# Row-paired projection and output matmuls, per-head q loads through DRAM, and a reworked context merge and reciprocal path, with new buffer counts

A Trainium2 kernel in Tile, reviewed for correctness before it was run.

## The reference

~~~python
import numpy as np
import jax
import jax.numpy as jnp
def _softmax(x, axis=-1):
    return jax.nn.softmax(x, axis=axis)
def _gelu(x):
    return jax.nn.gelu(x, approximate=True)
def _silu(x):
    return jax.nn.silu(x)
def _sigmoid(x):
    return jax.nn.sigmoid(x)
def _layernorm(x, axis=-1, eps=1e-05):
    m = jnp.mean(x, axis=axis, keepdims=True)
    v = jnp.var(x, axis=axis, keepdims=True)
    return (x - m) / jnp.sqrt(v + eps)
def _scatter_add(tgt, idx, src, axis=0):
    return tgt.at[idx].add(src)
def _segment_sum(src, seg, n):
    return jax.ops.segment_sum(src, seg, n)
kernel_name = 'mk_cond_resid_d1_seqx_r2_c37050'
def setup_inputs(seed: int=0):
    np.random.seed(seed)
    _w = jnp.asarray
    def _rec_inputs():
        import jax
        import jax.numpy as jnp
        _rk = jax.random.key(seed)
        x = 7.22e-05 + 1 * jax.random.normal(jax.random.fold_in(_rk, 1), (8, 512, 1024), jnp.float32)
        _lenS = 512 - jax.random.randint(jax.random.fold_in(_rk, 7), (8,), 0, max(1, 512 // 4) + 1, jnp.int32)
        _lenS2 = 512 - jax.random.randint(jax.random.fold_in(_rk, 8), (8,), 0, max(1, 512 // 4) + 1, jnp.int32)
        cond_2048 = jax.random.bernoulli(jax.random.fold_in(_rk, 11), 0.5063, (8, 1024)).astype(jnp.float32)
        return (x, cond_2048)
    x, cond_2048 = _rec_inputs()
    def _L0_cond_setup():
        import jax, jax.numpy as jnp
        import numpy as np
        NH = 8
        NEG = -1e+30
        key = jax.random.key(seed)
        k1, k2, k3, k4 = jax.random.split(key, 4)
        B, D, T = (4, 512, 1024)
        x = jax.random.normal(k1, (B, D, T), dtype=jnp.float32)
        mask = jax.random.randint(k2, (B, T), 0, 2).astype(jnp.float32)
        lim = float(np.sqrt(6.0 / (D + D)))
        Wq = jax.random.uniform(k3, (D, D), dtype=jnp.float32, minval=-lim, maxval=lim)
        Wo = jax.random.uniform(k4, (D, D), dtype=jnp.float32, minval=-lim, maxval=lim)
        return {'x': x, 'mask': mask, 'Wq': Wq, 'Wo': Wo}
    _L0_cond_all = _L0_cond_setup()
    _L0_cond_in = {k: v for k, v in _L0_cond_all.items() if k in ('Wq', 'Wo')}
    del _L0_cond_all
    return {'x': x, 'cond_2048': cond_2048, 'L0_cond_Wq': _L0_cond_in['Wq'], 'L0_cond_Wo': _L0_cond_in['Wo']}
def reference(x, cond_2048, L0_cond_Wq, L0_cond_Wo):
    import jax
    import jax.numpy as jnp
    def _L0_cond_ref(x, mask, Wq, Wo):
        import jax, jax.numpy as jnp
        import numpy as np
        NH = 8
        NEG = -1e+30
        B, D, T = x.shape
        dk = D // NH
        scale = 1.0 / jnp.sqrt(jnp.asarray(dk, x.dtype))
        xt = jnp.transpose(x, (0, 2, 1))
        q = xt @ Wq.T
        qh = q.reshape(B, T, NH, dk).transpose(0, 2, 1, 3)
        scores = scale * jnp.einsum('bhqd,bhkd->bhqk', qh, qh)
        cmask = mask[:, None, None, :]
        rmask = mask[:, None, :, None]
        logits = (scores * cmask + (1.0 - cmask) * NEG) * rmask
        attn = jax.nn.softmax(logits, axis=-1)
        ctx = jnp.einsum('bhqk,bhkd->bhqd', attn, qh)
        ctx = ctx.transpose(0, 2, 1, 3).reshape(B, T, D)
        out = ctx @ Wo.T
        return jnp.transpose(out, (0, 2, 1))
    x = x + _L0_cond_ref(x, cond_2048, L0_cond_Wq, L0_cond_Wo)
    return x
_drawn_inputs = setup_inputs
def setup_inputs(seed=0):
    import zlib
    import numpy as np
    out = dict(_drawn_inputs(seed))
    spreads = {}
    factors = {}
    for name, (base, spread) in spreads.items():
        noise = np.random.default_rng([zlib.crc32(name.encode()), seed]).standard_normal(out[name].shape)
        drawn = base * np.exp(spread * noise) if base else spread * noise
        out[name] = jnp.asarray(drawn.astype(out[name].dtype))
    for name, factor in factors.items():
        out[name] = (out[name] * factor).astype(out[name].dtype)
    return out
~~~

## The kernel before

This version passed the check below.

~~~python
import math
from collections import deque
from contextlib import ExitStack
import concourse.bass as bass
import concourse.tile as tile
from concourse import mybir
from concourse.masks import make_identity
from concourse._compat import with_exitstack
F32 = mybir.dt.float32
AF = mybir.ActivationFunctionType
ALU = mybir.AluOpType
PSUM = bass.MemoryType.PSUM
DRAM = bass.MemoryType.DRAM
NH = 8
NEG = -1e30
BIG = 3.0e38
Q = 32
@with_exitstack
def kernel_body(
    ctx: ExitStack,
    tc: tile.TileContext,
    x: bass.AP,
    mask: bass.AP,
    wq: bass.AP,
    wo: bass.AP,
    out: bass.AP,
):
    nc = tc.nc
    B, D, T = x.shape
    P = 128
    DK = D // NH
    SCALE = 1.0 / math.sqrt(DK)
    ND = D // P
    NT = T // P
    NB = 512
    NN = T // NB
    G = NB // P
    A = P // Q
    const = ctx.enter_context(tc.tile_pool(name="const", bufs=1))
    sb = ctx.enter_context(tc.tile_pool(name="sb", bufs=2))
    ps = ctx.enter_context(tc.tile_pool(name="ps", bufs=2, space=PSUM))
    dr = ctx.enter_context(tc.tile_pool(name="dr", bufs=2, space=DRAM))
    ident = const.tile([P, P], F32, name="ident")
    make_identity(nc, ident)
    wqT = const.tile([P, ND, D], F32, name="wqT")
    woT = const.tile([P, ND, D], F32, name="woT")
    def bank(name):
        return ps.tile([P, NB], F32, tag="t", name=name, bufs=4)
    xs, cqs, ncs, npens = {}, {}, {}, {}
    def load_batch(b):
        xs[b] = []
        for c in range(ND):
            xt = sb.tile([P, T], F32, tag="x", name=f"x_{b}_{c}", bufs=ND)
            nc.sync.dma_start(xt, x[b, c * P : (c + 1) * P, :])
            xs[b].append(xt)
    def load_mask(b):
        cq = sb.tile([P, NT], F32, tag="cq", name=f"cq_{b}")
        with nc.allow_non_contiguous_dma(reason="a column of the mask"):
            nc.sync.dma_start(cq, mask[b].rearrange("(t p) -> p t", p=P))
        n = sb.tile([P, NB], F32, tag="nc", name=f"nc_{b}")
        for r in range(2):
            nc.sync.dma_start(
                n[r * DK : (r + 1) * DK, :],
                mask[b, r * NB : (r + 1) * NB].partition_broadcast(DK),
            )
        nc.gpsimd.tensor_scalar(n, n, -SCALE, None, ALU.mult)
        npen = sb.tile([P, T], F32, tag="npen", name=f"npen_{b}")
        nc.sync.dma_start(npen, mask[b].partition_broadcast(P))
        nc.gpsimd.tensor_scalar(npen, npen, -1.0, NEG, ALU.add, ALU.mult)
        cqs[b], ncs[b], npens[b] = cq, n, npen
    def load_weights(w, nm):
        wn = sb.tile([P, ND, D], F32, tag="r", name=f"{nm}_n")
        nc.sync.dma_start(wn, w.rearrange("(c p) d -> p c d", p=P))
        return wn
    def turn_weights(wn, wT, nm):
        for dc in range(ND):
            pt = bank(f"{nm}_t{dc}")
            for ec in range(ND):
                nc.tensor.transpose(
                    pt[:, ec * P : (ec + 1) * P], wn[:, ec, dc * P : (dc + 1) * P], ident
                )
            if dc % 2:
                nc.scalar.copy(wT[:, dc, :], pt)
            else:
                nc.vector.tensor_copy(wT[:, dc, :], pt)
    q2s, k2s, v4s = {}, {}, {}
    def prep_tasks(b, pr):
        nm = f"{b}_{pr}"
        qT = sb.tile([P, T], F32, tag="qT", name=f"qT_{nm}", bufs=1)
        def project(n):
            cols = slice(n * NB, (n + 1) * NB)
            pq = bank(f"pq_{nm}_{n}")
            for dc in range(ND):
                nc.tensor.matmul(
                    pq,
                    wqT[:, dc, pr * P : (pr + 1) * P],
                    xs[b][dc][:, cols],
                    start=(dc == 0),
                    stop=(dc == ND - 1),
                )
            nc.scalar.copy(qT[:, cols], pq)
            if n < NN - 1:
                return
            for h in range(2):
                rows = slice(h * DK, (h + 1) * DK)
                q2 = sb.tile([P, T], F32, tag="q2", name=f"q2_{nm}_{h}", bufs=3)
                nc.sync.dma_start(q2[0:DK, :], qT[rows, :])
                nc.sync.dma_start(q2[DK:P, 0:NB], qT[rows, NB:T])
                nc.sync.dma_start(q2[DK:P, NB:T], qT[rows, 0:NB])
                k2 = sb.tile([P, NB], F32, tag="k2", name=f"k2_{nm}_{h}", bufs=3)
                nc.gpsimd.tensor_tensor(k2, q2[:, 0:NB], ncs[b], ALU.mult)
                q2s[b, pr, h], k2s[b, pr, h] = q2, k2
        def values():
            v = sb.tile([P, T], F32, tag="v", name=f"v_{nm}", bufs=1)
            nc.vector.transpose(
                v.rearrange("p (j b) -> p b j", j=Q), qT.rearrange("p (b j) -> p b j", j=Q)
            )
            vds[b, pr] = dr.tile([P, T], F32, tag="vd", name=f"vd_{nm}", bufs=3)
            nc.sync.dma_start(vds[b, pr], v)
        return [lambda n=n: project(n) for n in range(NN)] + [values]
    vds = {}
    def spread(b, pr, h):
        if (b, pr) not in vds:
            return
        v4 = sb.tile([P, DK, T // Q], F32, tag="v4", name=f"v4_{b}_{pr}_{h}", bufs=2)
        for a in range(A):
            nc.sync.dma_start(
                v4[a * Q : (a + 1) * Q, :, :].rearrange("i (d j) b -> i d (j b)", d=2),
                vds[b, pr][h * DK : (h + 1) * DK, :].rearrange("(d i) n -> i d n", i=Q),
            )
        v4s[b, pr, h] = v4
    es, rs, sums, ris, tes, rbs, cTs, avs = {}, {}, {}, {}, {}, {}, {}, {}
    def scores(u):
        b, pr, h, c = u
        nm = "%d_%d_%d_%d" % u
        q2, k2 = q2s[b, pr, h], k2s[b, pr, h]
        s = ps.tile([P, T], F32, tag="s", name=f"s_{nm}")
        for r in range(2):
            at = (c * P + r * NB) % T
            nc.tensor.matmul(
                s[:, r * NB : (r + 1) * NB],
                q2[r * DK : (r + 1) * DK, at : at + P],
                k2[r * DK : (r + 1) * DK, :],
                start=True,
                stop=True,
            )
        if c == 0:
            sums[b, pr, h] = sb.tile([P, NT], F32, tag="sum", name=f"sum_{nm}")
            rs[b, pr, h] = sb.tile([P, T // Q, NT, Q], F32, tag="r", name=f"r_{nm}")
        e = sb.tile([P, T], F32, tag="e", name=f"e_{nm}", bufs=4)
        least = sb.tile([P, 1], F32, tag="least", name=f"least_{nm}", bufs=4)
        nc.vector.tensor_tensor_reduce(
            e, s, npens[b], cqs[b][:, c : c + 1], BIG, ALU.add, ALU.min, least
        )
        nc.scalar.activation(
            e, e, AF.Exp, bias=least, scale=-1.0, accum_out=sums[b, pr, h][:, c : c + 1]
        )
        es[u] = e
    def turn(u):
        b, pr, h, c = u
        nc.vector.transpose(
            rs[b, pr, h][:, :, c, :], es.pop(u).rearrange("p (b j) -> p b j", j=Q)
        )
    def invert(head):
        ris[head] = sb.tile([P, NT], F32, tag="ri", name="ri_%d_%d_%d" % head)
        nc.vector.reciprocal(ris[head], sums.pop(head))
    def shares(head):
        b, pr, h = head
        nm = "%d_%d_%d" % head
        ri = ris.pop(head)
        pt = bank(f"pr_{nm}")
        nc.tensor.transpose(pt[:NT, :P], ri, ident)
        rt = sb.tile([NT, P], F32, tag="rt", name=f"rt_{nm}")
        nc.scalar.copy(rt, pt[:NT, :P])
        row = dr.tile([NT, P], F32, tag="row", name=f"row_{nm}")
        nc.sync.dma_start(row, rt)
        if h == 0:
            rbs[b, pr] = sb.tile([P, T], F32, tag="rb", name=f"rb_{nm}", bufs=1)
        nc.sync.dma_start(
            rbs[b, pr][h * DK : (h + 1) * DK, :],
            row.rearrange("t p -> (t p)").partition_broadcast(DK),
        )
    def attend(head, part):
        b, pr, h = head
        nm = "%d_%d_%d" % head
        v4, r = v4s[head], rs[head]
        if part == 0:
            avs[head] = [bank(f"av_{nm}_{a}") for a in range(A)]
        av = avs[head]
        for g in range(part * A // 2, (part + 1) * A // 2):
            for t in range(NT):
                m = t % 2
                for a in range(A):
                    nc.tensor.matmul(
                        av[a][m * DK : (m + 1) * DK, 0 : NT * Q],
                        v4[a * Q : (a + 1) * Q, :, A * t + g],
                        r[a * Q : (a + 1) * Q, A * t + g, :, :].rearrange("p c j -> p (c j)"),
                        start=(g == 0 and t < 2),
                        stop=(g == A - 1 and t >= NT - 2),
                    )
        if part == 0:
            return
        rows = slice(h * DK, (h + 1) * DK)
        if h == 0:
            tes[b, pr] = [
                sb.tile([P, NT, A, Q], F32, tag=f"te{m}", name=f"te{m}_{nm}", bufs=1)
                for m in range(2)
            ]
            cTs[b, pr] = [
                sb.tile([P, NB], F32, tag="cT", name=f"cT_{nm}_{n}", bufs=10) for n in range(NN)
            ]
        te = tes[b, pr]
        for a in range(A):
            for m in range(2):
                nc.scalar.copy(
                    te[m][rows, :, a, :],
                    av[a][m * DK : (m + 1) * DK, 0 : NT * Q].rearrange("p (c j) -> p c j", j=Q),
                )
        del avs[head], rs[head]
        flat = [te[m].rearrange("p c a j -> p (c a j)") for m in range(2)]
        for n in range(NN):
            cols = slice(n * NB, (n + 1) * NB)
            nc.gpsimd.tensor_tensor(
                flat[0][rows, cols], flat[0][rows, cols], flat[1][rows, cols], ALU.add
            )
            nc.gpsimd.tensor_tensor(
                cTs[b, pr][n][rows, :], flat[0][rows, cols], rbs[b, pr][rows, cols], ALU.mult
            )
        if h == 1 and pr == ND - 1:
            outs.extend(lambda ec=ec, n=n: output(b, ec, n) for n in range(NN) for ec in range(ND))
    def output(b, ec, n):
        nm = f"{b}_{ec}_{n}"
        cols = slice(n * NB, (n + 1) * NB)
        xr = sb.tile([P, NB], F32, tag="xr", name=f"xr_{nm}")
        nc.sync.dma_start(xr, x[b, ec * P : (ec + 1) * P, cols])
        po = bank(f"po_{nm}")
        for dc in range(ND):
            nc.tensor.matmul(
                po,
                woT[:, dc, ec * P : (ec + 1) * P],
                cTs[b, dc][n],
                start=(dc == 0),
                stop=(dc == ND - 1),
            )
        o = sb.tile([P, NB], F32, tag="o", name=f"o_{nm}")
        nc.scalar.copy(o, po)
        nc.gpsimd.tensor_tensor(o, o, xr, ALU.add)
        nc.gpsimd.dma_start(out[b, ec * P : (ec + 1) * P, cols], o)
    order = [(b, pr) for b in range(B) for pr in range(ND)]
    heads = [(b, pr, h) for b, pr in order for h in range(2)]
    preps, outs = deque(), deque()
    with tc.manual_schedule():
        wqn = load_weights(wq, "wq")
        load_batch(0)
        load_mask(0)
        won = load_weights(wo, "wo")
        turn_weights(wqn, wqT, "wq")
        for task in prep_tasks(*order[0]):
            task()
        for h in range(2):
            spread(*order[0], h)
        turn_weights(won, woT, "wo")
        last = None
        for i in range(len(heads) + 1):
            head = heads[i] if i < len(heads) else None
            before = heads[i - 1] if i else None
            if head:
                b, pr, h = head
                if h == 0:
                    nxt = order.index((b, pr)) + 1
                    if nxt < len(order):
                        preps.extend(prep_tasks(*order[nxt]))
                elif pr == ND - 2 and b + 1 < B:
                    load_batch(b + 1)
                    load_mask(b + 1)
            for s in range(NT // 2):
                for c in (2 * s, 2 * s + 1):
                    if head:
                        scores((*head, c))
                    if last:
                        turn(last)
                        if last[3] == NT - 1:
                            invert(last[:3])
                    last = (*head, c) if head else None
                if s in (1, 2) and before:
                    attend(before, s - 1)
                    if s == 2 and order.index(before[:2]) + 1 < len(order):
                        spread(*order[order.index(before[:2]) + 1], before[2])
                if s in (0, 3):
                    if preps:
                        preps.popleft()()
                    if outs and not (head and head[2] == 0):
                        outs.popleft()()
                if s == 0 and before:
                    shares(before)
        while outs:
            outs.popleft()()
_INS = ['x', 'cond_2048', 'L0_cond_Wq', 'L0_cond_Wo']
_OUTS = [((8, 512, 1024), 'float32')]
def kernel(**inputs):
    import numpy as _np
    import concourse.bacc as _bacc
    import concourse.tile as _tile
    from concourse import mybir as _mybir
    from concourse.bass_utils import run_bass_kernel_spmd as _run
    nc = _bacc.Bacc("TRN2", target_bir_lowering=False, num_devices=1)
    arrays, args = {}, []
    for name in _INS:
        a = _np.ascontiguousarray(inputs[name])
        arrays[f"in_{name}_dram"] = a
        args.append(nc.dram_tensor(f"in_{name}_dram", a.shape, _mybir.dt.from_np(a.dtype), kind="ExternalInput").ap())
    for i, (shape, dtype) in enumerate(_OUTS):
        dt = _mybir.dt.from_np(_np.dtype(dtype))
        args.append(nc.dram_tensor(f"out_{i}_dram", shape, dt, kind="ExternalOutput").ap())
    with _tile.TileContext(nc) as tc:
        kernel_body(tc, *args)
    r = _run(nc, [arrays], core_ids=[0])
    got = tuple(r.results[0][f"out_{i}_dram"] for i in range(len(_OUTS)))
    return got[0]
~~~

## The change

The projection and output matmuls are split into 64-row contractions, so that the two halves of T run side by side in the two row halves of the PE array; the turned weights are stored twice for this. The projected q goes to DRAM and each head's q2 and k2 are loaded one head ahead. The odd key groups' transposed probabilities are written with their query chunks rotated by four. The two partial contexts then merge with two half-swap DMAs and full 128-partition GpSimd operations. Reciprocals are turned with a 32x32 DVE transpose instead of a PE transpose, and several buffer counts are lowered to pay for the larger weights.

~~~diff
--- before.py
+++ after.py
@@ -33,32 +33,41 @@
     ND = D // P
     NT = T // P
     NB = 512
     NN = T // NB
+    NF = D // DK
+    W = NB // 2
     G = NB // P
     A = P // Q
     const = ctx.enter_context(tc.tile_pool(name="const", bufs=1))
     sb = ctx.enter_context(tc.tile_pool(name="sb", bufs=2))
     ps = ctx.enter_context(tc.tile_pool(name="ps", bufs=2, space=PSUM))
     dr = ctx.enter_context(tc.tile_pool(name="dr", bufs=2, space=DRAM))
     ident = const.tile([P, P], F32, name="ident")
     make_identity(nc, ident)
-    wqT = const.tile([P, ND, D], F32, name="wqT")
-    woT = const.tile([P, ND, D], F32, name="woT")
+    wqT = const.tile([P, NF, D], F32, name="wqT")
+    woT = const.tile([P, NF, D], F32, name="woT")
+    ris = [const.tile([P, Q], F32, name=f"ri_{i}") for i in range(2)]
+    for ri in ris:
+        nc.gpsimd.memset(ri, 1.0)
     def bank(name):
         return ps.tile([P, NB], F32, tag="t", name=name, bufs=4)
     xs, cqs, ncs, npens = {}, {}, {}, {}
     def load_batch(b):
         xs[b] = []
-        for c in range(ND):
-            xt = sb.tile([P, T], F32, tag="x", name=f"x_{b}_{c}", bufs=ND)
-            nc.sync.dma_start(xt, x[b, c * P : (c + 1) * P, :])
+        for c in range(NF):
+            xt = sb.tile([P, NB], F32, tag="x", name=f"x_{b}_{c}", bufs=NF)
+            for r in range(NN):
+                nc.sync.dma_start(
+                    xt[r * DK : (r + 1) * DK, :],
+                    x[b, c * DK : (c + 1) * DK, r * NB : (r + 1) * NB],
+                )
             xs[b].append(xt)
     def load_mask(b):
         cq = sb.tile([P, NT], F32, tag="cq", name=f"cq_{b}")
         with nc.allow_non_contiguous_dma(reason="a column of the mask"):
             nc.sync.dma_start(cq, mask[b].rearrange("(t p) -> p t", p=P))
-        n = sb.tile([P, NB], F32, tag="nc", name=f"nc_{b}")
+        n = sb.tile([P, NB], F32, tag="nc", name=f"nc_{b}", bufs=1)
         for r in range(2):
             nc.sync.dma_start(
                 n[r * DK : (r + 1) * DK, :],
                 mask[b, r * NB : (r + 1) * NB].partition_broadcast(DK),
@@ -78,47 +87,55 @@
             for ec in range(ND):
                 nc.tensor.transpose(
                     pt[:, ec * P : (ec + 1) * P], wn[:, ec, dc * P : (dc + 1) * P], ident
                 )
-            if dc % 2:
-                nc.scalar.copy(wT[:, dc, :], pt)
-            else:
-                nc.vector.tensor_copy(wT[:, dc, :], pt)
-    q2s, k2s, v4s = {}, {}, {}
+            for h in range(2):
+                for r in range(2):
+                    dst = wT[r * DK : (r + 1) * DK, 2 * dc + h, :]
+                    src = pt[h * DK : (h + 1) * DK, :]
+                    if r:
+                        nc.scalar.copy(dst, src)
+                    else:
+                        nc.vector.tensor_copy(dst, src)
+    qds, q2s, k2s, v4s = {}, {}, {}, {}
+    def load_head(b, pr, h):
+        q2 = sb.tile([P, T], F32, tag="q2", name=f"q2_{b}_{pr}_{h}")
+        k2 = sb.tile([P, NB], F32, tag="k2", name=f"k2_{b}_{pr}_{h}")
+        qd = qds[b, pr][h * DK : (h + 1) * DK, :]
+        nc.sync.dma_start(q2[0:DK, :], qd)
+        nc.sync.dma_start(q2[DK:P, 0:NB], qd[:, NB:T])
+        nc.sync.dma_start(q2[DK:P, NB:T], qd[:, 0:NB])
+        nc.gpsimd.tensor_tensor(k2, q2[:, 0:NB], ncs[b], ALU.mult)
+        q2s[b, pr, h], k2s[b, pr, h] = q2, k2
     def prep_tasks(b, pr):
         nm = f"{b}_{pr}"
         qT = sb.tile([P, T], F32, tag="qT", name=f"qT_{nm}", bufs=1)
-        def project(n):
-            cols = slice(n * NB, (n + 1) * NB)
-            pq = bank(f"pq_{nm}_{n}")
-            for dc in range(ND):
-                nc.tensor.matmul(
-                    pq,
-                    wqT[:, dc, pr * P : (pr + 1) * P],
-                    xs[b][dc][:, cols],
-                    start=(dc == 0),
-                    stop=(dc == ND - 1),
-                )
-            nc.scalar.copy(qT[:, cols], pq)
-            if n < NN - 1:
-                return
-            for h in range(2):
-                rows = slice(h * DK, (h + 1) * DK)
-                q2 = sb.tile([P, T], F32, tag="q2", name=f"q2_{nm}_{h}", bufs=3)
-                nc.sync.dma_start(q2[0:DK, :], qT[rows, :])
-                nc.sync.dma_start(q2[DK:P, 0:NB], qT[rows, NB:T])
-                nc.sync.dma_start(q2[DK:P, NB:T], qT[rows, 0:NB])
-                k2 = sb.tile([P, NB], F32, tag="k2", name=f"k2_{nm}_{h}", bufs=3)
-                nc.gpsimd.tensor_tensor(k2, q2[:, 0:NB], ncs[b], ALU.mult)
-                q2s[b, pr, h], k2s[b, pr, h] = q2, k2
+        def project(i):
+            cols = slice(i * W, (i + 1) * W)
+            pq = [bank(f"pq_{nm}_{i}_{r}") for r in range(NN)]
+            for c in range(NF):
+                for r in range(NN):
+                    rows = slice(r * DK, (r + 1) * DK)
+                    nc.tensor.matmul(
+                        pq[r][:, :W],
+                        wqT[rows, c, pr * P : (pr + 1) * P],
+                        xs[b][c][rows, cols],
+                        start=(c == 0),
+                        stop=(c == NF - 1),
+                    )
+            for r in range(NN):
+                nc.scalar.copy(qT[:, r * NB + i * W : r * NB + (i + 1) * W], pq[r][:, :W])
+            if i == 1:
+                qds[b, pr] = dr.tile([P, T], F32, tag="qd", name=f"qd_{nm}", bufs=3)
+                nc.sync.dma_start(qds[b, pr], qT)
         def values():
             v = sb.tile([P, T], F32, tag="v", name=f"v_{nm}", bufs=1)
             nc.vector.transpose(
                 v.rearrange("p (j b) -> p b j", j=Q), qT.rearrange("p (b j) -> p b j", j=Q)
             )
             vds[b, pr] = dr.tile([P, T], F32, tag="vd", name=f"vd_{nm}", bufs=3)
             nc.sync.dma_start(vds[b, pr], v)
-        return [lambda n=n: project(n) for n in range(NN)] + [values]
+        return [lambda i=i: project(i) for i in range(2)] + [values]
     vds = {}
     def spread(b, pr, h):
         if (b, pr) not in vds:
             return
@@ -128,9 +145,9 @@
                 v4[a * Q : (a + 1) * Q, :, :].rearrange("i (d j) b -> i d (j b)", d=2),
                 vds[b, pr][h * DK : (h + 1) * DK, :].rearrange("(d i) n -> i d n", i=Q),
             )
         v4s[b, pr, h] = v4
-    es, rs, sums, ris, tes, rbs, cTs, avs = {}, {}, {}, {}, {}, {}, {}, {}
+    es, rs, sums, rbs, cTs, avs = {}, {}, {}, {}, {}, {}
     def scores(u):
         b, pr, h, c = u
         nm = "%d_%d_%d_%d" % u
         q2, k2 = q2s[b, pr, h], k2s[b, pr, h]
@@ -146,9 +163,9 @@
             )
         if c == 0:
             sums[b, pr, h] = sb.tile([P, NT], F32, tag="sum", name=f"sum_{nm}")
             rs[b, pr, h] = sb.tile([P, T // Q, NT, Q], F32, tag="r", name=f"r_{nm}")
-        e = sb.tile([P, T], F32, tag="e", name=f"e_{nm}", bufs=4)
+        e = sb.tile([P, T], F32, tag="e", name=f"e_{nm}", bufs=3)
         least = sb.tile([P, 1], F32, tag="least", name=f"least_{nm}", bufs=4)
         nc.vector.tensor_tensor_reduce(
             e, s, npens[b], cqs[b][:, c : c + 1], BIG, ALU.add, ALU.min, least
         )
@@ -157,30 +174,32 @@
         )
         es[u] = e
     def turn(u):
         b, pr, h, c = u
-        nc.vector.transpose(
-            rs[b, pr, h][:, :, c, :], es.pop(u).rearrange("p (b j) -> p b j", j=Q)
-        )
+        r = rs[b, pr, h].rearrange("p (t g) c j -> p t g c j", g=A)
+        e = es.pop(u).rearrange("p (t g j) -> p t g j", g=A, j=Q)
+        for m in range(2):
+            at = (c + m * NT // 2) % NT
+            nc.vector.transpose(r[:, m::2, :, at, :], e[:, m::2, :, :])
     def invert(head):
-        ris[head] = sb.tile([P, NT], F32, tag="ri", name="ri_%d_%d_%d" % head)
-        nc.vector.reciprocal(ris[head], sums.pop(head))
-    def shares(head):
         b, pr, h = head
         nm = "%d_%d_%d" % head
-        ri = ris.pop(head)
-        pt = bank(f"pr_{nm}")
-        nc.tensor.transpose(pt[:NT, :P], ri, ident)
-        rt = sb.tile([NT, P], F32, tag="rt", name=f"rt_{nm}")
-        nc.scalar.copy(rt, pt[:NT, :P])
+        ri = ris[h]
+        nc.vector.reciprocal(ri[:, :NT], sums.pop(head))
+        rt = sb.tile([P, Q], F32, tag="rt", name=f"rt_{nm}")
+        nc.vector.transpose(rt, ri)
         row = dr.tile([NT, P], F32, tag="row", name=f"row_{nm}")
-        nc.sync.dma_start(row, rt)
-        if h == 0:
-            rbs[b, pr] = sb.tile([P, T], F32, tag="rb", name=f"rb_{nm}", bufs=1)
-        nc.sync.dma_start(
-            rbs[b, pr][h * DK : (h + 1) * DK, :],
-            row.rearrange("t p -> (t p)").partition_broadcast(DK),
-        )
+        for a in range(A):
+            nc.sync.dma_start(row[:, a * Q : (a + 1) * Q], rt[a * Q : a * Q + NT, :])
+        rb = sb.tile([P, NB], F32, tag="rb", name=f"rb_{nm}")
+        for r in range(NN):
+            nc.sync.dma_start(
+                rb[r * DK : (r + 1) * DK, :],
+                row[r * NT // 2 : (r + 1) * NT // 2, :]
+                .rearrange("t p -> (t p)")
+                .partition_broadcast(DK),
+            )
+        rbs[head] = rb
     def attend(head, part):
         b, pr, h = head
         nm = "%d_%d_%d" % head
         v4, r = v4s[head], rs[head]
@@ -199,54 +218,51 @@
                         stop=(g == A - 1 and t >= NT - 2),
                     )
         if part == 0:
             return
-        rows = slice(h * DK, (h + 1) * DK)
-        if h == 0:
-            tes[b, pr] = [
-                sb.tile([P, NT, A, Q], F32, tag=f"te{m}", name=f"te{m}_{nm}", bufs=1)
-                for m in range(2)
-            ]
-            cTs[b, pr] = [
-                sb.tile([P, NB], F32, tag="cT", name=f"cT_{nm}_{n}", bufs=10) for n in range(NN)
-            ]
-        te = tes[b, pr]
+        te = sb.tile([P, NT, A, Q], F32, tag="te", name=f"te_{nm}", bufs=1)
         for a in range(A):
-            for m in range(2):
-                nc.scalar.copy(
-                    te[m][rows, :, a, :],
-                    av[a][m * DK : (m + 1) * DK, 0 : NT * Q].rearrange("p (c j) -> p c j", j=Q),
+            nc.scalar.copy(
+                te[:, :, a, :], av[a][:, 0 : NT * Q].rearrange("p (c j) -> p c j", j=Q)
+            )
+        del avs[head], rs[head]
+        te = te.rearrange("p c a j -> p (c a j)")
+        tx = sb.tile([P, NB], F32, tag="tx", name=f"tx_{nm}", bufs=1)
+        nc.sync.dma_start(tx[0:DK, :], te[DK:P, NB:T])
+        nc.sync.dma_start(tx[DK:P, :], te[0:DK, NB:T])
+        nc.gpsimd.tensor_tensor(tx, tx, te[:, 0:NB], ALU.add)
+        cTs[head] = []
+        for i in range(2):
+            cols = slice(i * W, (i + 1) * W)
+            cT = sb.tile([P, W], F32, tag="cT", name=f"cT_{nm}_{i}", bufs=20)
+            nc.gpsimd.tensor_tensor(cT, tx[:, cols], rbs[head][:, cols], ALU.mult)
+            cTs[head].append(cT)
+        del rbs[head]
+        if h == 1 and pr == ND - 1:
+            outs.extend(lambda ec=ec, i=i: output(b, ec, i) for i in range(2) for ec in range(ND))
+    def output(b, ec, i):
+        nm = f"{b}_{ec}_{i}"
+        x3 = x[b, ec * P : (ec + 1) * P, :].rearrange("p (r t) -> p r t", r=NN)
+        o3 = out[b, ec * P : (ec + 1) * P, :].rearrange("p (r t) -> p r t", r=NN)
+        cols = slice(i * W, (i + 1) * W)
+        xr = sb.tile([P, NN, W], F32, tag="xr", name=f"xr_{nm}")
+        nc.sync.dma_start(xr, x3[:, :, cols])
+        po = [bank(f"po_{nm}_{r}") for r in range(NN)]
+        for f in range(NF):
+            for r in range(NN):
+                rows = slice(r * DK, (r + 1) * DK)
+                nc.tensor.matmul(
+                    po[r][:, :W],
+                    woT[rows, f, ec * P : (ec + 1) * P],
+                    cTs[b, f // 2, f % 2][i][rows, :],
+                    start=(f == 0),
+                    stop=(f == NF - 1),
                 )
-        del avs[head], rs[head]
-        flat = [te[m].rearrange("p c a j -> p (c a j)") for m in range(2)]
-        for n in range(NN):
-            cols = slice(n * NB, (n + 1) * NB)
-            nc.gpsimd.tensor_tensor(
-                flat[0][rows, cols], flat[0][rows, cols], flat[1][rows, cols], ALU.add
-            )
-            nc.gpsimd.tensor_tensor(
-                cTs[b, pr][n][rows, :], flat[0][rows, cols], rbs[b, pr][rows, cols], ALU.mult
-            )
-        if h == 1 and pr == ND - 1:
-            outs.extend(lambda ec=ec, n=n: output(b, ec, n) for n in range(NN) for ec in range(ND))
-    def output(b, ec, n):
-        nm = f"{b}_{ec}_{n}"
-        cols = slice(n * NB, (n + 1) * NB)
-        xr = sb.tile([P, NB], F32, tag="xr", name=f"xr_{nm}")
-        nc.sync.dma_start(xr, x[b, ec * P : (ec + 1) * P, cols])
-        po = bank(f"po_{nm}")
-        for dc in range(ND):
-            nc.tensor.matmul(
-                po,
-                woT[:, dc, ec * P : (ec + 1) * P],
-                cTs[b, dc][n],
-                start=(dc == 0),
-                stop=(dc == ND - 1),
-            )
-        o = sb.tile([P, NB], F32, tag="o", name=f"o_{nm}")
-        nc.scalar.copy(o, po)
+        o = sb.tile([P, NN, W], F32, tag="o", name=f"o_{nm}")
+        for r in range(NN):
+            nc.scalar.copy(o[:, r, :], po[r][:, :W])
         nc.gpsimd.tensor_tensor(o, o, xr, ALU.add)
-        nc.gpsimd.dma_start(out[b, ec * P : (ec + 1) * P, cols], o)
+        nc.gpsimd.dma_start(o3[:, :, cols], o)
     order = [(b, pr) for b in range(B) for pr in range(ND)]
     heads = [(b, pr, h) for b, pr in order for h in range(2)]
     preps, outs = deque(), deque()
     with tc.manual_schedule():
@@ -257,16 +273,20 @@
         turn_weights(wqn, wqT, "wq")
         for task in prep_tasks(*order[0]):
             task()
         for h in range(2):
+            load_head(*order[0], h)
+        for h in range(2):
             spread(*order[0], h)
         turn_weights(won, woT, "wo")
         last = None
         for i in range(len(heads) + 1):
             head = heads[i] if i < len(heads) else None
             before = heads[i - 1] if i else None
             if head:
                 b, pr, h = head
+                if i and i + 1 < len(heads):
+                    load_head(*heads[i + 1])
                 if h == 0:
                     nxt = order.index((b, pr)) + 1
                     if nxt < len(order):
                         preps.extend(prep_tasks(*order[nxt]))
@@ -290,10 +310,8 @@
                     if preps:
                         preps.popleft()()
                     if outs and not (head and head[2] == 0):
                         outs.popleft()()
-                if s == 0 and before:
-                    shares(before)
         while outs:
             outs.popleft()()
 _INS = ['x', 'cond_2048', 'L0_cond_Wq', 'L0_cond_Wo']
 _OUTS = [((8, 512, 1024), 'float32')]
~~~

## The check

The check is the build for the chip, then a run in the instruction-level simulator with its race detector on. The run must end, and the outputs must be finite and agree with the reference within bounds. The ways it can end:

A. it passes
B. a data race: two accesses to the same memory (SBUF, PSUM or DRAM) that nothing orders, a PSUM bank conflict among them
C. a semaphore race: a wait that different increments can meet, or an increment or clear that is not ordered with a wait and can change what the wait sees
D. deadlock or hang: instructions wait on each other for ever, whether the build finds the cycle, the simulator stops, or the run times out
E. NaN or inf turns up in an output or on the way
F. wrong values: finite, but they differ from the reference by more than the check allows
G. a read of memory that was never written or still holds another tile's data, or an access out of bounds
H. the build refuses the kernel: no space, an operand or instruction that the hardware rules do not allow, or a check of the builder such as low-precision accumulation
I. the chip stops the program with an error

## The review, before the run

**SBUF space, the least trusted place.** The Trainium skill's SBUF page gives 224 KiB per partition less 16 KiB of DMA scratch, so 208 KiB = 212,992 bytes.

Version before, in bytes:
- const: 16,896.
- x 16,384; nc 4,096; npen 8,192; r 65,536; qT 4,096; q2 12,288; k2 6,144; v 4,096; v4 16,384; e 16,384.
- rt 1,024; rb 4,096; te0 and te1 8,192; cT 20,480; xr 4,096; o 4,096.
- cq, sum, ri, least: about 208.
- Total: 212,688. It fits with about 300 bytes spare.

Changes:
- `wqT` and `woT` as `[P, NF, D]`: +16,384. The two const `ri`: +256. tx: +2,048.
- nc −2,048; q2 −4,096; k2 −2,048; e −4,096; te −4,096; rt −768; old ri −64.
- x, cT, rb, xr and o are unchanged in total: `rb` halves in width but takes the pool's default of two buffers.
- Net: +1,472.

The new total is 214,160 bytes, or 209.1 KiB. That is about 1.1 KiB over, and padding small tiles only adds to it. The trims do not pay for the doubled weights.

**Slot order of `nc`.** `name=f"nc_{b}", bufs=1` leaves one slot.
- At head (b,2,1) the loop issues `load_head` for (b,3,0), then `load_mask(b + 1)`, whose first DMA into nc_{b+1} needs nc_b released.
- nc_b is still read by k2 of (b,3,1). That `load_head` is issued one head later, and its q2 DMAs sit on the same sync queue, behind the nc DMA.
- If `manual_schedule` keeps each queue in code order, this is a cycle: nc DMA → k2 multiply → q2 DMA → nc DMA. The GpSimd scaling of `n` also precedes that k2.
- In the old code both k2 were made in `project`, before `load_mask`. This is a second serious fault, hidden if space is refused first.

**Other slots.**
- x: all eight tiles of batch b have had their last use, `project(1)` of (b,3) at head (b,2,0), before `load_batch(b + 1)`. Safe.
- q2 and k2 with two buffers: head i+1 loads while head i is read, and head i−1's scores are already issued. Safe.
- cT with 20: sixteen per batch plus four. At (b+1,1,1) GpSimd must wait for the fourth output's matmuls, which do not depend on that GpSimd work. Safe, as before.
- te, tx: each waits only on the previous head's DMAs and GpSimd work. Safe.

**PSUM.** `s` takes 2 × 2 banks and `t` takes four. `attend` holds four from s=1 to s=2, and projections and outputs take two at s=0 or 3. The paired row tiles write separate banks (`pq[r]`, `po[r]`), each with its own start and stop. Safe.

**Layout.**
- `at = (c + m * NT // 2) % NT` puts odd groups' chunk c at c+4. Rows 64–127 of te therefore hold chunks 4–7 in columns 0:512 and chunks 0–3 in 512:1024.
- The two tx DMAs pair them so that rows 0–63 hold queries 0–511 and rows 64–127 hold 512–1023. `rb` is filled in the same split. Correct.
- `wT[r * DK..., 2 * dc + h, :]` duplicates each 64-feature block on both row halves, matching `f // 2, f % 2` and the x tiles. Correct.

**Reciprocals.** DVE transpose gives rt[32a+t, j] = ri[32a+j, t]. Four DMAs place rows a·32 to a·32+8 into `row`. Columns 8–31 of ri hold the memset 1.0, so nothing unwritten is read.

**Data order.** `qds` is written at s=3 of the previous pair's first head, before its `load_head`. `rbs` is made at s=0 and read at s=2. Tile orders both.

**Numerics.** fp32 throughout, with only the accumulation split changed.

The four-dimensional `nc.vector.transpose` operands have three free dims; a small doubt remains about the builder.

Chances: A 0.10, B 0.02, C 0.01, D 0.28, E 0.01, F 0.03, G 0.02, H 0.52, I 0.01.

Forecast: H

## The result

The version was refused by the build.

~~~text
ValueError: Not enough space for pool "sb" with 176.5 kb per partition, max_allocated=0 in MemoryType.SB. There was 175.09375 kb per partition left
  Pool allocated at kernel.py:42
  line 334, in kernel: kernel_body(tc, *args)
~~~

## The repair

A later version passed the same check. Against the failing version:

~~~diff
--- before.py
+++ after.py
@@ -66,6 +66,11 @@
         cq = sb.tile([P, NT], F32, tag="cq", name=f"cq_{b}")
         with nc.allow_non_contiguous_dma(reason="a column of the mask"):
             nc.sync.dma_start(cq, mask[b].rearrange("(t p) -> p t", p=P))
+        npen = sb.tile([P, T], F32, tag="npen", name=f"npen_{b}")
+        nc.sync.dma_start(npen, mask[b].partition_broadcast(P))
+        nc.gpsimd.tensor_scalar(npen, npen, -1.0, NEG, ALU.add, ALU.mult)
+        cqs[b], npens[b] = cq, npen
+    def load_key_mask(b):
         n = sb.tile([P, NB], F32, tag="nc", name=f"nc_{b}", bufs=1)
         for r in range(2):
             nc.sync.dma_start(
@@ -73,10 +78,7 @@
                 mask[b, r * NB : (r + 1) * NB].partition_broadcast(DK),
             )
         nc.gpsimd.tensor_scalar(n, n, -SCALE, None, ALU.mult)
-        npen = sb.tile([P, T], F32, tag="npen", name=f"npen_{b}")
-        nc.sync.dma_start(npen, mask[b].partition_broadcast(P))
-        nc.gpsimd.tensor_scalar(npen, npen, -1.0, NEG, ALU.add, ALU.mult)
-        cqs[b], ncs[b], npens[b] = cq, n, npen
+        ncs[b] = n
     def load_weights(w, nm):
         wn = sb.tile([P, ND, D], F32, tag="r", name=f"{nm}_n")
         nc.sync.dma_start(wn, w.rearrange("(c p) d -> p c d", p=P))
@@ -98,6 +100,8 @@
                         nc.vector.tensor_copy(dst, src)
     qds, q2s, k2s, v4s = {}, {}, {}, {}
     def load_head(b, pr, h):
+        if pr == 0 and h == 0:
+            load_key_mask(b)
         q2 = sb.tile([P, T], F32, tag="q2", name=f"q2_{b}_{pr}_{h}")
         k2 = sb.tile([P, NB], F32, tag="k2", name=f"k2_{b}_{pr}_{h}")
         qd = qds[b, pr][h * DK : (h + 1) * DK, :]
@@ -175,11 +179,14 @@
         es[u] = e
     def turn(u):
         b, pr, h, c = u
-        r = rs[b, pr, h].rearrange("p (t g) c j -> p t g c j", g=A)
-        e = es.pop(u).rearrange("p (t g j) -> p t g j", g=A, j=Q)
-        for m in range(2):
-            at = (c + m * NT // 2) % NT
-            nc.vector.transpose(r[:, m::2, :, at, :], e[:, m::2, :, :])
+        r = rs[b, pr, h].rearrange("p (n m) c j -> p n m c j", m=2)[:, :, :, c, :]
+        other = Q * ((c + NT // 2) % NT - c)
+        pattern = [list(d) for d in r.ap]
+        pattern[2][0] += other
+        nc.vector.transpose(
+            bass.AP(r.tensor, r.offset, pattern),
+            es.pop(u).rearrange("p (n m j) -> p n m j", m=2, j=Q),
+        )
     def invert(head):
         b, pr, h = head
         nm = "%d_%d_%d" % head
@@ -190,7 +197,7 @@
         row = dr.tile([NT, P], F32, tag="row", name=f"row_{nm}")
         for a in range(A):
             nc.sync.dma_start(row[:, a * Q : (a + 1) * Q], rt[a * Q : a * Q + NT, :])
-        rb = sb.tile([P, NB], F32, tag="rb", name=f"rb_{nm}")
+        rb = sb.tile([P, NB], F32, tag="rb", name=f"rb_{nm}", bufs=1)
         for r in range(NN):
             nc.sync.dma_start(
                 rb[r * DK : (r + 1) * DK, :],
@@ -206,16 +213,16 @@
         if part == 0:
             avs[head] = [bank(f"av_{nm}_{a}") for a in range(A)]
         av = avs[head]
-        for g in range(part * A // 2, (part + 1) * A // 2):
-            for t in range(NT):
-                m = t % 2
+        for t in range(NT):
+            for m in range(2):
+                k = A * t + 2 * part + m
                 for a in range(A):
                     nc.tensor.matmul(
                         av[a][m * DK : (m + 1) * DK, 0 : NT * Q],
-                        v4[a * Q : (a + 1) * Q, :, A * t + g],
-                        r[a * Q : (a + 1) * Q, A * t + g, :, :].rearrange("p c j -> p (c j)"),
-                        start=(g == 0 and t < 2),
-                        stop=(g == A - 1 and t >= NT - 2),
+                        v4[a * Q : (a + 1) * Q, :, k],
+                        r[a * Q : (a + 1) * Q, k, :, :].rearrange("p c j -> p (c j)"),
+                        start=(part == 0 and t == 0),
+                        stop=(part == 1 and t == NT - 1),
                     )
         if part == 0:
             return
~~~

## Which parts matter

Each of these was run through the same check:

- only the part of the repair at lines 178 to 182 (from `r = rs[b, pr, h].rearrange("p (t g) c j -> p t g c j", g=A)`) of the failing version: was refused by the build, as before
- only the part of the repair at lines 193 to 193 (from `rb = sb.tile([P, NB], F32, tag="rb", name=f"rb_{nm}")`) of the failing version: deadlocked ("DeadlockException: Deadlock detected! / Tile nc_1_1462 (needed by I-1463, InstDMACopy from kernel.py::71) is waiting for a slot of tag 'nc' of pool 'sb' (bufs=1); all of that tag's slots are held by nc_0_107. / Tile te_0_2_1_1934 (needed by I-1935, InstTensorCopy from kernel.py::224) is waiting for a slot of tag 'te' of pool 'sb' (bufs=1); all of that tag's slots are held by te_0_2_0_1672.")
- only the part of the repair at lines 209 to 218 (from `for g in range(part * A // 2, (part + 1) * A // 2):`) of the failing version: was refused by the build, as before
- the repair without its part at lines 178 to 182 (from `r = rs[b, pr, h].rearrange("p (t g) c j -> p t g c j", g=A)`) of the failing version: gave wrong values ("output 0 (8, 512, 1024): relative error 7.300e+00 (under 2e-2 is asked for); farthest at (2, 307, 867): -75.56525421142578 for 1.1546648740768433")
- the repair without its part at lines 193 to 193 (from `rb = sb.tile([P, NB], F32, tag="rb", name=f"rb_{nm}")`) of the failing version: was refused by the build, as before
- the repair without its part at lines 209 to 218 (from `for g in range(part * A // 2, (part + 1) * A // 2):`) of the failing version: gave wrong values ("output 0 (8, 512, 1024): relative error 7.300e+00 (under 2e-2 is asked for); farthest at (2, 307, 867): -75.56525421142578 for 1.1546648740768433")

## Why

**Fault.** The `sb` pool asks for more SBUF than is left. Bytes per partition, counted from the `tile()` calls at the largest size per tag:

- r 65,536; cT 20 × 1,024 = 20,480; x 16,384; v4 16,384; e 12,288
- npen 8,192; q2 8,192
- qT, k2, v, te, rb, xr and o, 4,096 each: 28,672
- nc 2,048; tx 2,048; rt 256
- sum of these: 180,480

The small tiles add 256: cq 64, sum 64, and least 4 × 32 if each `[P, 1]` slot is rounded up to 32 bytes. The total is 180,736 bytes, exactly the tool's 176.5 kb. The tool had 175.09375 kb left, or 179,296 bytes, so the pool is 1,440 bytes over.

**How it arose.** `wqT` and `woT` as `[P, NF, D]` grow const by 16,384 bytes, and the two `ri` tiles add 256. The trims in `sb` return less than that. `rb` was halved in width to `[P, NB]`, but without a `bufs` it takes the pool's two slots, so it costs 4,096 bytes as before. By the same count and the same limit, the earlier version fitted with about 32 bytes spare.

**What removes the refusal.** `rb = sb.tile([P, NB], F32, tag="rb", name=f"rb_{nm}", bufs=1)` returns 2,048 bytes, so 178,688 fits with 608 to spare. The runs decide it: alone, this part gets past the refusal, and the repair without it is refused. It is a real cure. `invert` writes a head's rb at the start of a trip, `attend` reads it at s=2 of that trip, and the next rb is written one trip later.

**Second fault, uncovered by that part alone.**

- `nc` has `bufs=1`. On trip i=5, head (0,2,1), `load_mask(1)` issues the first write of nc_1.
- The last reader of the holder nc_0 is the k2 multiply of `load_head(0,3,1)`. That call comes later in code, on trip i=6, and its q2 DMAs follow the nc_1 DMA on the sync queue.
- The tx DMAs that read te_0_2_0 also follow on that queue, at s=2 of trip i=5. So te_0_2_0 keeps its slot, and te_0_2_1, first written on trip i=6, waits behind it. The te entry is a consequence.

This reading takes each queue to run in code order under `manual_schedule`, which agrees with the message.

The repair moves the nc load into `load_key_mask`, called from `load_head` at `pr == 0 and h == 0`. For batch 1 that is trip i=7, after nc_0's last reader. Two nc slots would need 180,736 bytes again, so moving the load suits the space. This part was never run alone or left out alone. That it cures the deadlock rests on the code, and on the three runs that include it with `rb` and finish: the whole repair and the two that gave wrong values.

**Not part of the cause.** The new `turn` and the new loop in `attend` are two halves of one layout change: odd groups are now taken by the parity of k instead of t. Each alone was refused as before. With only one present, key groups whose t and g parities differ are added to the query chunk four away, in either case the same groups. That fits the identical wrong value in both runs.

**Not settled.** `rb` plus the key-mask move, with the old `turn` and `attend`, is the smallest likely repair; not run. Const comes to 33,536 bytes; with the 179,296 left that makes 212,832, which is 160 below 208 KiB, and nothing shown accounts for the 160.

## On a chip

Nothing reaches a chip, because the build stops at allocation. The shortage is nevertheless real: the Trainium skill's SBUF page leaves about 208 KiB per partition after the descriptor scratch, and const and `sb` together need about 209.3 KiB.

## The review in hindsight

The forecast was right, and so was its cause. The deciding step was summing every tag of both versions: "The trims do not pay for the doubled weights." It also saw that "`rb` halves in width but takes the pool's default of two buffers", which is the line the repair changes.

The count was slightly low. It took `least` as 4 bytes a slot, which gave 180,624 for `sb` against the tool's 180,736; 32 bytes a slot gives the tool's figure. The "about 300 bytes spare" for the earlier version was really nearer 32. Neither changes the outcome.

The second prediction, "nc DMA → k2 multiply → q2 DMA → nc DMA", was confirmed by the run with only the `rb` part: it deadlocked with nc_1 waiting for nc_0, and the review had said this would be "hidden if space is refused first". The doubt about the four-dimensional `nc.vector.transpose` was unneeded: the run that kept that `turn` built and produced values.

## What to carry to other kernels

When a change enlarges constant tiles, sum every tag as its largest tile times its `bufs`, with small tiles rounded up, and compare with what the constants leave; halving a tile saves nothing if it also goes from one slot to a pool default of two. When a tag is cut to one slot, find the last reader of the old tile and check that it comes before the next tile's first write in code order. Moving a reader later, as the per-head k2 loads did here, can break a tag whose load stayed where it was. After a space refusal is cured, look again for faults that it hid.
